# A change to a kernel

A Trainium2 kernel in raw Bass. Each change is traced through the code before it is run; then its result is given, and at the end why.

## The reference

~~~python
import numpy as np
import jax
import jax.numpy as jnp
def _softmax(x, axis=-1):
    return jax.nn.softmax(x, axis=axis)
def _gelu(x):
    return jax.nn.gelu(x, approximate=True)
def _silu(x):
    return jax.nn.silu(x)
def _sigmoid(x):
    return jax.nn.sigmoid(x)
def _layernorm(x, axis=-1, eps=1e-05):
    m = jnp.mean(x, axis=axis, keepdims=True)
    v = jnp.var(x, axis=axis, keepdims=True)
    return (x - m) / jnp.sqrt(v + eps)
def _scatter_add(tgt, idx, src, axis=0):
    return tgt.at[idx].add(src)
def _segment_sum(src, seg, n):
    return jax.ops.segment_sum(src, seg, n)
kernel_name = 'mk_recurrent_d1_jaxref_r4_087aae'
def setup_inputs(seed: int=0):
    np.random.seed(seed)
    _w = jnp.asarray
    def _L0_attn_setup():
        import jax, jax.numpy as jnp
        import numpy as np
        import math
        EPS_LN = 1e-05
        SCALE = 16.0
        def layer_norm(x, g):
            mean = jnp.mean(x, axis=-1, keepdims=True)
            var = jnp.var(x, axis=-1, keepdims=True)
            return (x - mean) * jax.lax.rsqrt(var + EPS_LN) * g
        def l2norm(t):
            n = jnp.linalg.norm(t, axis=-1, keepdims=True)
            return t / jnp.maximum(n, 1e-12)
        key = jax.random.key(seed)
        ks = jax.random.split(key, 4)
        b, n, dim, h, dh = (4, 512, 256, 8, 64)
        inner = h * dh
        x = jax.random.normal(ks[0], (b, n, dim), dtype=jnp.float32)
        Wq = jax.random.normal(ks[1], (dim, inner), dtype=jnp.float32) * dim ** (-0.5)
        Wkv = jax.random.normal(ks[2], (dim, 2 * dh), dtype=jnp.float32) * dim ** (-0.5)
        Wout = jax.random.normal(ks[3], (inner, dim), dtype=jnp.float32) * inner ** (-0.5)
        norm_g = jnp.ones((dim,), dtype=jnp.float32)
        out_norm_g = jnp.ones((dim,), dtype=jnp.float32)
        return {'x': x, 'norm_g': norm_g, 'Wq': Wq, 'Wkv': Wkv, 'Wout': Wout, 'out_norm_g': out_norm_g}
    _L0_attn_in = _L0_attn_setup()
    def _L0_ffn_setup():
        import jax, jax.numpy as jnp
        import numpy as np
        TOP_K = 2
        CAP_FACTOR = 1.25
        def _gelu(x):
            return 0.5 * x * (1.0 + jnp.tanh(jnp.sqrt(2.0 / jnp.pi) * (x + 0.044715 * x ** 3)))
        key = jax.random.key(seed)
        ks = jax.random.split(key, 6)
        B, S, D, F, E = (4, 512, 256, 1024, 8)
        return {'hidden_states': jax.random.normal(ks[0], (B, S, D), dtype=jnp.float32), 'wr': jax.random.normal(ks[1], (E, D), dtype=jnp.float32) * 0.02, 'w1': jax.random.normal(ks[2], (E, D, F), dtype=jnp.float32) * 0.02, 'b1': jnp.zeros((E, F), dtype=jnp.float32), 'w2': jax.random.normal(ks[3], (E, F, D), dtype=jnp.float32) * 0.02, 'b2': jnp.zeros((E, D), dtype=jnp.float32)}
    _L0_ffn_in = _L0_ffn_setup()
    _d = {'L0_attn_x': _L0_attn_in['x'], 'L0_attn_norm_g': _L0_attn_in['norm_g'], 'L0_attn_Wq': _L0_attn_in['Wq'], 'L0_attn_Wkv': _L0_attn_in['Wkv'], 'L0_attn_Wout': _L0_attn_in['Wout'], 'L0_attn_out_norm_g': _L0_attn_in['out_norm_g'], 'L0_ffn_wr': _L0_ffn_in['wr'], 'L0_ffn_w1': _L0_ffn_in['w1'], 'L0_ffn_b1': _L0_ffn_in['b1'], 'L0_ffn_w2': _L0_ffn_in['w2'], 'L0_ffn_b2': _L0_ffn_in['b2']}
    _x0 = _d['L0_attn_x']
    _d['L0_attn_x'] = jax.random.normal(jax.random.fold_in(jax.random.key(seed), 1), (4, 2048, 256), dtype=_x0.dtype)
    del _x0
    return _d
def reference(L0_attn_x, L0_attn_norm_g, L0_attn_Wq, L0_attn_Wkv, L0_attn_Wout, L0_attn_out_norm_g, L0_ffn_wr, L0_ffn_w1, L0_ffn_b1, L0_ffn_w2, L0_ffn_b2):
    def _L0_attn_ref(x, norm_g, Wq, Wkv, Wout, out_norm_g):
        import jax, jax.numpy as jnp
        import numpy as np
        import math
        EPS_LN = 1e-05
        SCALE = 16.0
        def layer_norm(x, g):
            mean = jnp.mean(x, axis=-1, keepdims=True)
            var = jnp.var(x, axis=-1, keepdims=True)
            return (x - mean) * jax.lax.rsqrt(var + EPS_LN) * g
        def l2norm(t):
            n = jnp.linalg.norm(t, axis=-1, keepdims=True)
            return t / jnp.maximum(n, 1e-12)
        b, n, dim = x.shape
        h = 8
        dh = Wkv.shape[-1] // 2
        xn = layer_norm(x, norm_g)
        q = xn @ Wq
        kv = xn @ Wkv
        k, v = (kv[..., :dh], kv[..., dh:])
        q = q.reshape(b, n, h, dh).transpose(0, 2, 1, 3)
        q = q * SCALE
        q = l2norm(q)
        k = l2norm(k)
        rs = math.sqrt(SCALE)
        q = q * rs
        k = k * rs
        sim = jnp.einsum('bhid,bjd->bhij', q, k)
        attn = jax.nn.softmax(sim.astype(jnp.float32), axis=-1).astype(sim.dtype)
        out = jnp.einsum('bhij,bjd->bhid', attn, v)
        out = out.transpose(0, 2, 1, 3).reshape(b, n, h * dh)
        out = out @ Wout
        return layer_norm(out, out_norm_g)
    def _L0_ffn_ref(hidden_states, wr, w1, b1, w2, b2):
        import jax, jax.numpy as jnp
        import numpy as np
        TOP_K = 2
        CAP_FACTOR = 1.25
        def _gelu(x):
            return 0.5 * x * (1.0 + jnp.tanh(jnp.sqrt(2.0 / jnp.pi) * (x + 0.044715 * x ** 3)))
        B, S, D = hidden_states.shape
        E = wr.shape[0]
        x = hidden_states.reshape(-1, D)
        T = x.shape[0]
        logits = x @ wr.T
        vals, idx = jax.lax.top_k(logits, TOP_K)
        sparse = jnp.full((T, E), -jnp.inf, dtype=logits.dtype)
        sparse = sparse.at[jnp.arange(T)[:, None], idx].set(vals)
        gating = jax.nn.softmax(sparse, axis=-1)
        cap = max(8, int(max(1, T * TOP_K // E) * CAP_FACTOR))
        mask = (idx[:, :, None] == jnp.arange(E)).any(axis=1)
        pos = jnp.cumsum(mask.astype(jnp.int32), axis=0) - 1
        keep = mask & (pos < cap)
        slot = jnp.where(keep, pos, cap)
        e_grid = jnp.broadcast_to(jnp.arange(E)[None, :], (T, E))
        t_grid = jnp.broadcast_to(jnp.arange(T)[:, None], (T, E))
        dispatch = jnp.full((E, cap + 1), T, dtype=jnp.int32)
        dispatch = dispatch.at[e_grid, slot].set(t_grid)[:, :cap]
        x_pad = jnp.concatenate([x, jnp.zeros((1, D), x.dtype)], axis=0)
        g_pad = jnp.concatenate([gating, jnp.zeros((1, E), gating.dtype)], axis=0)
        xg = x_pad[dispatch]
        h = _gelu(jnp.einsum('ecd,edf->ecf', xg, w1) + b1[:, None, :])
        y = jnp.einsum('ecf,efd->ecd', h, w2) + b2[:, None, :]
        g = g_pad[dispatch, jnp.arange(E)[:, None]]
        wy = y * g[..., None]
        out = jax.ops.segment_sum(wy.reshape(-1, D), dispatch.reshape(-1), num_segments=T + 1)[:T]
        return out.reshape(B, S, D)
    x = L0_attn_x
    xn = _layernorm(x, axis=-1)
    s = _L0_attn_ref(xn, L0_attn_norm_g, L0_attn_Wq, L0_attn_Wkv, L0_attn_Wout, L0_attn_out_norm_g)
    g = _silu(_L0_ffn_ref(xn, L0_ffn_wr, L0_ffn_w1, L0_ffn_b1, L0_ffn_w2, L0_ffn_b2))
    x = x + s * g
    return x
_drawn_inputs = setup_inputs
def setup_inputs(seed=0):
    import zlib
    import numpy as np
    out = dict(_drawn_inputs(seed))
    spreads = {'L0_attn_norm_g': (1.0, 0.583),
     'L0_attn_out_norm_g': (1.0, 0.6),
     'L0_ffn_b1': (0.0, 0.573),
     'L0_ffn_b2': (0.0, 0.1)}
    factors = {}
    for name, (base, spread) in spreads.items():
        noise = np.random.default_rng([zlib.crc32(name.encode()), seed]).standard_normal(out[name].shape)
        drawn = base * np.exp(spread * noise) if base else spread * noise
        out[name] = jnp.asarray(drawn.astype(out[name].dtype))
    for name, factor in factors.items():
        out[name] = (out[name] * factor).astype(out[name].dtype)
    return out
~~~

## The kernel

This version passes the check below. Parts that the changes do not touch are left out, as marked.

~~~python
from contextlib import ExitStack
import numpy as np
import concourse.bass as bass
from concourse import mybir
F32 = mybir.dt.float32
F16 = mybir.dt.float16
BF16 = mybir.dt.bfloat16
I32 = mybir.dt.int32
ALU = mybir.AluOpType
ACT = mybir.ActivationFunctionType
AX = mybir.AxisListType.X
P = 128
GT = 4
TOP_K = 2
# ... lines 15 to 21 left out
class Queue:
    def __init__(self, engine):
        self.engine, self.passed = engine, {}
    def wait_ge(self, sem, value):
        if value > self.passed.get(id(sem), 0):
            self.engine.wait_ge(sem, value)
            self.passed[id(sem)] = value
# ... lines 29 to 31 left out
    def at(self, slot):
        while self.now < slot:
            yield
# ... lines 35 to 39 left out
class Ring:
    def __init__(self, banks):
        self.banks = [(b, None) for b in banks]
    def take(self, sem, value):
        bank, free = self.banks.pop(0)
        self.banks.append((bank, (sem, value)))
        return bank, free
def build_program(nc, x, norm_g, Wq, Wkv, Wout, out_norm_g, wr, w1, b1, w2, b2, out):
    B, S, D = x.shape
# ... lines 49 to 51 left out
    E, _, F = w1.shape
    T = B * S
    NT = T // P
    GP = GT * P
    NG = NT // GT
    BG = S // GP
    KB = S // P
    DC = D // P
    FC = F // P
    IC = INNER // P
    CAP = max(8, int(max(1, T * TOP_K // E) * 1.25))
    CT = CAP // P
    ROWS = E * CAP
# ... lines 65 to 67 left out
    STEPS = H * NPAIR
    NSTEP = NG * STEPS
    NQ = CT // GT
    FG = E * NQ
    XG = 2 * BG - 1
    CUT = (XG + 1) * STEPS
    EARLY = (XG + 1) * GT
    assert DH == 64 and D == 256 and GP == BANK and CAP % GP == 0 and NT * E == BANK
    x_rows = x.rearrange("b s d -> (b s) d")
    out_rows = out.rearrange("b s d -> (b s) d")
    x_groups = x_rows.rearrange("(g j p) d -> g p j d", j=GT, p=P)
# ... lines 79 to 89 stand in the diff
    slots = [("pre", i, 0) for i in range(PRE)]
    def attention_slots(first, end):
# ... lines 92 to 95 left out
    for fg in range(FG + 1):
        if fg < FG:
            slots += [("hidden", fg, f) for f in range(FC)]
        if fg + 1 < FG:
# ... lines 100 to 104 left out
    place = {}
    for at, (kind, a, b) in enumerate(slots):
# ... lines 107 to 111 left out
    base = [place["scores", STEPS * g] for g in range(NG)]
    experts_at = place["turn", 0, 0]
# ... lines 114 to 128 left out
    C_AT = [base[XG + 1] + 20 + 13 * t if t < EARLY else O_AT[t] + 9 for t in range(NT)]
    C_ORDER = sorted(range(NT), key=lambda t: C_AT[t])
    C_SEQ = {t: i for i, t in enumerate(C_ORDER)}
    R_AT = S_AT[-1] + 12
    SCATTER_AT = R_AT + 44
# ... lines 134 to 141 left out
    with ExitStack() as ctx:
        def sb(name, shape, dt):
            return ctx.enter_context(nc.sbuf_tensor(name, shape, dt))
        def sem(name):
            return ctx.enter_context(nc.semaphore(name))
        def flat(buf, dt):
            names = " ".join("abcd"[:len(buf.shape) - 1])
            return buf[tuple([slice(None)] * len(buf.shape))].rearrange(f"p {names} -> p ({names})").bitcast(dt)
        def cut(row, i, shape):
            n = int(np.prod(shape))
            piece = row[:, i * n:(i + 1) * n]
            return piece if len(shape) == 1 else piece.rearrange("p (a b) -> p a b", a=shape[0])
# ... lines 154 to 159 left out
        ident16 = sb("ident16", [P, P], F16)
        identb = sb("identb", [P, P], BF16)
# ... lines 162 to 168 stand in the diff
        b1T = sb("b1T", [P, E * FC], F32)
        out_g = sb("out_g", [P, D], F32)
# ... lines 171 to 174 left out
        wo_hl = sb("wo_hl", [P, IC, 2 * D], BF16)
        raw = [sb(f"raw{i}", [P, 1024], F32) for i in range(2)]
        mean1 = sb("mean1", [P, NT, 2], F32)
        rstd = sb("rstd", [P, NG, 2, GT], F32)
        half_rstd = sb("half_rstd", [P, NT], F32)
        logits = sb("logits", [P, NT, E], F32)
# ... lines 181 to 192 stand in the diff
        k_small = sb("k_small", [P, 3, GT], F32)
        khl = sb("khl", [P, GT, 2, 2, DH], F16)
# ... lines 195 to 197 left out
        qhl = sb("qhl", [P, H, 2, DH], F16)
        xT = sb("xT", [P, 2 * DC, S], F16)
        kT = [sb(f"kT{i}", [P, 2, S], F16) for i in range(2)]
        vhl_row = [sb(f"vhl{i}", [P, KB * VW], BF16) for i in range(2)]
        vhl = [v[:, :].rearrange("p (k w) -> p k w", k=KB) for v in vhl_row]
        qT = [sb(f"qT{i}", [P, H, GP], F16) for i in range(2)]
# ... lines 204 to 210 left out
        h_f32 = [sb(f"h_f32{i}", [P, GP], F32)[:, :] for i in range(2)]
        PAIR = 2 * BANK
        arena = sb("arena", [P, 32 * 1024], mybir.dt.uint8)
        p_f32 = arena[:, 0:NP * PAIR * 4].bitcast(F32).rearrange("p (n c) -> p n c", n=NP)
        p_top = arena[:, 0:NP * PAIR * 4].bitcast(BF16).rearrange("p (n c t) -> p n c t", n=NP, t=2)
        p_lo = arena[:, NP * PAIR * 4:NP * PAIR * 6].bitcast(BF16).rearrange("p (n c) -> p n c", n=NP)
        h_hi = [arena[:, i * 8192:(i + 1) * 8192].bitcast(BF16).rearrange("p (f c) -> p f c", f=FC) for i in (0, 1)]
        h_lo = [arena[:, i * 8192:(i + 1) * 8192].bitcast(BF16).rearrange("p (f c) -> p f c", f=FC) for i in (2, 3)]
        w1_hi = [sb(f"w1_hi{i}", [P, DC, F], BF16) for i in range(2)]
        w1_lo = [sb(f"w1_lo{i}", [P, DC, F], BF16) for i in range(2)]
        w2_hl = [sb(f"w2_hl{i}", [P, FC, 2 * D], BF16) for i in range(2)]
        xg = [cut(flat(att[(XG + 1) % 2], F16), i, [GT, 2 * D]) for i in range(2)]
        yout = [cut(flat(att[XG % 2], F32), i, [GT, D]) for i in range(2)]
        xgT = [cut(flat(kT[1], F16), i, [2 * DC, GP]) for i in range(2)]
        b2_rows = [cut(flat(vhl_row[1], F32), i, [D]) for i in range(2)]
        y_got = [cut(flat(w1_lo[0], F32), i, [TOP_K, D]) for i in range(2)]
# ... lines 227 to 235 stand in the diff
        def xT_of(g):
            return xT[:, :, g * GP:(g + 1) * GP] if g < BG else xT_out[:, :, :]
        def work(buf, n):
            v = buf[:, :, :].rearrange("p a b -> p (a b)").bitcast(F32)
            return [v[:, i * 512:(i + 1) * 512].rearrange("p (t e) -> p t e", e=E) for i in range(n)]
# ... lines 241 to 243 left out
        iota_i = work(w2_hl[1], 4)[0].bitcast(I32)
        vecs = work(w2_hl[1], 4)[1].rearrange("p t e -> p (t e)")
        trash_v = work(w2_hl[1], 4)[2].rearrange("p t e -> p (t e)")
        m1, m2, best_key, dd, den, _, pk, kk = [vecs[:, i * NT:(i + 1) * NT] for i in range(8)]
        trash = [trash_v[:, k * NT:(k + 1) * NT] for k in range(TOP_K)]
        mask16 = work(w2_hl[1], 4)[3].bitcast(BF16).rearrange("p t e -> p (t e)")[:, 0:NT * E]
# ... lines 250 to 256 stand in the diff
        early_loaded = [sem(f"early_loaded{g}") for g in range(BG)]
        s_normed, s_hi, s_lo, s_turned, s_turned_copied, s_scored, s_logits = [sem(n) for n in (
            "s_normed", "s_hi", "s_lo", "s_turned", "s_turned_copied", "s_scored", "s_logits")]
        s_stored = [sem(f"s_stored{i}") for i in range(2)]
        xT_stored, xT_loaded, kv_projected, kv_copied = [sem(n) for n in (
            "xT_stored", "xT_loaded", "kv_projected", "kv_copied")]
        v_hi, v_split, k_sq, k_sum, k_var, k_rstd, k_scaled, k_hi, k_lo, k_turned, kT_copied = [
            sem(n) for n in ("v_hi", "v_split", "k_sq", "k_sum", "k_var", "k_rstd", "k_scaled", "k_hi", "k_lo",
                             "k_turned", "kT_copied")]
        q_projected, q_copied, q_squared, q_sum, q_var, q_rstd, q_scaled, q_hi, q_lo, q_turned, qT_copied = [
            sem(n) for n in ("q_projected", "q_copied", "q_squared", "q_sum", "q_var", "q_rstd", "q_scaled",
                             "q_hi", "q_lo", "q_turned", "qT_copied")]
        scored, exped, lowed, lowed_pool, weighed = [sem(n) for n in (
            "scored", "exped", "lowed", "lowed_pool", "weighed")]
        head_inv, divided = sem("head_inv"), sem("divided")
        o_lo, o_turned, oT_copied, o_projected, o_stat, o_aggr, o_var, o_rstd = [
            sem(n) for n in ("o_lo", "o_turned", "oT_copied", "o_projected", "o_stat", "o_aggr", "o_var", "o_rstd")]
        s_ready = sem("s_ready")
# ... lines 275 to 281 stand in the diff
            "xg_turned", "xgT_copied", "hidden", "gelued", "h_cast", "h_rest")]
        expert_out, y_done = sem("expert_out"), sem("y_done")
        y_stored = [sem(f"y_stored{i}") for i in range(2)]
        c_loaded = [sem(f"c_loaded{i}") for i in range(2)]
        y_gathered = [sem(f"y_gathered{i}") for i in range(2)]
        x_again_loaded = [sem(f"x_again_loaded{i}") for i in range(2)]
        out_stored = [sem(f"out_stored{i}") for i in range(2)]
        f_first, f_both, c_tanh, c_silu, c_times, c_added = [sem(n) for n in (
            "f_first", "f_both", "c_tanh", "c_silu", "c_times", "c_added")]
        NPIECE = 3 + 4 * E
        PIECE_AT = [1, 2, 7] + [W_AT[e] + 3 * k for e in range(E) for k in range(4)]
        parts_to = [2, 4, 5] + [6 + p for p in range(4 * E)]
# ... lines 294 to 328 left out
        def _(engine):
            pe, clock = Queue(engine), Clock()
            side = Ring(lent + side_banks)
            def small_transposes():
# ... lines 333 to 335 left out
                pe.wait_ge(pool_const, 2)
                for c in range(DC):
                    nc.tensor.transpose(bank[:, c * E:(c + 1) * E], wr_sb[:, c * P:(c + 1) * P], ident32[0:E, 0:E])
                nc.tensor.transpose(bank[:, 64:64 + E * FC], b1_sb[:, :],
                                    ident32[0:E * FC, 0:E * FC]).then_inc(small_turned, 1)
                yield
            def statistics(g):
                X = xT_of(g)
                for half in range(2):
                    yield from clock.at(S_AT[g] + 6 + half)
                    bank, free = side.take(s_turned_copied, 2 * g + half + 1)
                    where["xT", g, half] = bank
# ... lines 348 to 354 stand in the diff
                        for c in range(DC):
# ... lines 356 to 367 left out
                pe.wait_ge(wr_split, 3)
                for j in range(GT):
                    for kind, parts in ((0, 3), (1, 2)):
                        for c in range(DC):
                            at = j * 3 * E
                            t = nc.tensor.matmul(bank[:, at:at + parts * E], X[:, kind * DC + c, j * P:(j + 1) * P],
# ... lines 374 to 376 left out
                t.then_inc(s_scored, 1)
            def route():
                yield from clock.at(R_AT + 20)
                bank, free = side.take(routed, N_ROUTE["counted"])
# ... lines 381 to 387 stand in the diff
                nc.tensor.matmul(bank[:, :], upto[:, :], mask16, start=True, stop=True).then_inc(route_counted, 1)
            def await_xT(g):
                if g < BG:
                    pe.wait_ge(s_turned_copied, 2 * (g + 1))
                else:
                    pe.wait_ge(xT_loaded, 16 * (g - BG + 1))
            def prepare_kv(g):
                gi = g % BG
# ... lines 396 to 452 left out
            def project_out(t_id):
                g, j = divmod(t_id, GT)
                yield from clock.at(O_AT[t_id] + 3)
                bank, free = side.take(oT_copied, t_id + 1)
                where["oT", t_id] = bank
                if free:
                    pe.wait_ge(*free)
                pe.wait_ge(o_lo, t_id + 1)
                view = bank.bitcast(BF16)
                for k in range(2):
                    for c in range(IC):
                        cols = slice(c * P, (c + 1) * P)
                        part = o_rest[:, cols] if k else att_top[g % 2][:, j, cols, 1]
                        t = nc.tensor.transpose(view[:, (k * IC + c) * P:(k * IC + c + 1) * P], part, identb[:, :])
                t.then_inc(o_turned, 1)
                yield from clock.at(O_AT[t_id] + 5)
                bank, free = side.take(s_ready, t_id + 1)
                where["o", t_id] = bank
                if free:
                    pe.wait_ge(*free)
                pe.wait_ge(oT_copied, t_id + 1)
                pe.wait_ge(weights_lo, parts_to[2])
                n = 0
                for kind, at in ((0, 0), (0, D), (IC, 0)):
                    for c in range(IC):
                        t = nc.tensor.matmul(bank[:, 0:D], oT[:, kind + c, :], wo_hl[:, c, at:at + D],
                                             start=(n == 0), stop=(n == 3 * IC - 1))
                        n += 1
                t.then_inc(o_projected, 1)
            def scores(n):
# ... lines 483 to 485 left out
                pe.wait_ge(kT_copied, BG * b + 2 * pr // GT + 1)
                if n == CUT:
                    pe.wait_ge(gelued, FG * FC)
# ... lines 489 to 496 left out
            def weigh(n):
# ... lines 498 to 501 left out
                pe.wait_ge(v_split, BG * b + 2 * pr // GT + 1)
                if n == CUT:
                    pe.wait_ge(y_done, FG * GT)
# ... lines 505 to 521 left out
                        t = nc.tensor.matmul(bank[:, at:at + DH + 1], p_lo[:, s, cols], V[:, kb, 0:DH + 1],
                                             start=False, stop=(kb == KB - 1), skip_group_check=True)
# ... lines 524 to 530 stand in the diff
                    pe.wait_ge(*free)
                    view = bank.bitcast(F16)
                    n = 0
                    for k in range(2 * DC):
                        for j in range(2):
                            t = nc.tensor.transpose(view[:, n * P:(n + 1) * P],
                                                    xg[i][:, 2 * half + j, k * P:(k + 1) * P], ident16[:, :])
                            n += 1
                    t.then_inc(xg_turned, 1)
            def first_layer(fg, f):
                e, k = fg // NQ, fg * FC + f
# ... lines 542 to 553 left out
                t.then_inc(hidden, 1)
            def second_layer(fg, j):
                e, k = fg // NQ, fg * GT + j
                bank = acc_banks[j % 2]
                pe.wait_ge(h_rest, FC * (fg + 1))
# ... lines 559 to 590 left out
        def _(engine):
# ... lines 592 to 594 left out
            def small_copies():
                bank = where["small"]
                act.wait_ge(small_turned, 1)
                cast(wrT[:, :, :], bank[:, 0:DC * E].rearrange("p (c n) -> p c n", c=DC)).then_inc(small_copied, 1)
                cast(b1T[:, :], bank[:, 64:64 + E * FC]).then_inc(small_copied, 1)
                yield
            def weights(p):
                yield from clock.at(PIECE_AT[p] + 1)
                if p >= 3:
                    e = (p - 3) // 4
                    act.wait_ge(routed, N_ROUTE["all"])
                    act.wait_ge(expert_out, GT * NQ * (e - 1))
# ... lines 607 to 613 left out
            def statistics(g):
# ... lines 615 to 618 left out
                act.wait_ge(s_stored[i], 16 * (g // 2))
                cast(s_hl[i][:, :, 0, :], x_of(g)[:, :, :]).then_inc(s_hi, 1)
                for half in range(2):
                    yield from clock.at(S_AT[g] + 6 + half)
                    act.wait_ge(s_turned, 2 * g + half + 1)
                    if g >= BG:
                        act.wait_ge(s_scored, g)
                        act.wait_ge(xT_stored, 16 * (g - BG))
# ... lines 627 to 633 left out
            def prepare_kv(g):
# ... lines 635 to 645 left out
                act.wait_ge(scored, STEPS * BG * (b - 1))
                if b == 3:
                    act.wait_ge(hidden, FG * FC)
# ... lines 649 to 671 left out
            def project_out(t_id):
                yield from clock.at(O_AT[t_id] + 3)
                act.wait_ge(o_turned, t_id + 1)
                act.wait_ge(o_projected, t_id)
                cast(oT[:, :, :], where["oT", t_id].bitcast(BF16).rearrange(
                    "p (k c) -> p k c", k=2 * IC)).then_inc(oT_copied, 1)
            def combine(t_id):
                i = C_SEQ[t_id]
                f, w = c_work[i % 2][:, 0:D], c_work[i % 2][:, D:2 * D]
                yield from clock.at(C_AT[t_id] + 4)
                act.wait_ge(y_gathered[i % 2], 16 * TOP_K * (i // 2 + 1))
                act.wait_ge(routed, N_ROUTE["all"])
                act.wait_ge(c_added, i - 1)
                nc.scalar.activation(f, y_got[i % 2][:, 0, :], ACT.Copy,
                                     scale=gate[0][:, t_id:t_id + 1]).then_inc(f_first, 1)
                yield from clock.at(C_AT[t_id] + 6)
                act.wait_ge(f_both, i + 1)
                nc.scalar.activation(w, f, ACT.Tanh, scale=0.5).then_inc(c_tanh, 1)
            def exponent(n):
# ... lines 691 to 697 stand in the diff
                nc.scalar.activation(p_f32[:, n % NP, :], pairs[n % 2][:, :], ACT.Exp).then_inc(exped, 1)
            def copy_turned(fg):
                act.wait_ge(scored, CUT)
                act.wait_ge(hidden, FC * (fg - 1))
                for half in range(2):
                    act.wait_ge(xg_turned, 2 * fg + half + 1)
                    cast(xgT[fg % 2][:, :, half * 2 * P:(half + 1) * 2 * P],
                         where["xgT", fg, half].bitcast(F16).rearrange("p (k c) -> p k c", k=2 * DC)
                         ).then_inc(xgT_copied, 1)
            def gelu(fg, f):
                e, k = fg // NQ, fg * FC + f
                act.wait_ge(hidden, k + 1)
                act.wait_ge(h_rest, k - 1)
                act.wait_ge(small_copied, 2)
                nc.scalar.activation(h_f32[k % 2], lent[k % 4], ACT.Gelu_apprx_tanh,
                                     bias=b1T[:, e * FC + f:e * FC + f + 1]).then_inc(gelued, 1)
# ... lines 714 to 716 left out
                cast(h_hi[fg % 2][:, f, :], h_f32[k % 2]).then_inc(h_cast, 1)
            def main(kind, a, b):
# ... lines 719 to 723 left out
                elif kind == "hidden":
                    gelu(a, b)
            clock.run(slots, main, [small_copies()] + [weights(p) for p in range(NPIECE)] + [
                statistics(g) for g in range(NG)] + [route()] + [prepare_kv(g) for g in range(NG)] + [
                prepare_q(t) for t in range(NT)] + [project_out(t) for t in range(NT)] + [
                combine(t) for t in C_ORDER])
        @block.vector
        def _(engine):
# ... lines 732 to 738 stand in the diff
                nc.vector.tensor_copy(identb[:, :], ident32[:, :]).then_inc(dve_const, 1)
                yield from clock.at(1)
                dve.wait_ge(small_copied, 1)
                nc.vector.tensor_copy(wr_parts[:, :, 0, :], wrT[:, :, :]).then_inc(wr_split, 1)
                for k in range(2):
                    dve.wait_ge(wr_split, k + 1)
                    nc.vector.tensor_tensor(wrT[:, :, :], wrT[:, :, :], wr_parts[:, :, k, :],
                                            ALU.subtract).then_inc(wr_left, 1)
                    dve.wait_ge(wr_left, k + 1)
                    nc.vector.tensor_copy(wr_parts[:, :, k + 1, :], wrT[:, :, :]).then_inc(wr_split, 1)
# ... lines 749 to 759 left out
            def statistics(g):
# ... lines 761 to 764 left out
                else:
                    dve.wait_ge(s_loaded, 16 * (g - BG + 1))
# ... lines 767 to 790 left out
                dve.wait_ge(s_scored, g + 1)
                nc.vector.tensor_reduce(logits[:, g * GT:(g + 1) * GT, :], where["logits", g][:, 0:GT * 3 * E].rearrange(
                    "p (j k e) -> p j e k", j=GT, k=3), AX, ALU.add).then_inc(s_logits, 1)
            def route():
# ... lines 795 to 803 left out
                dve.wait_ge(s_logits, NG)
# ... lines 805 to 908 left out
            def prepare_kv(g):
# ... lines 910 to 916 left out
                if b >= 2:
                    dve.wait_ge(weighed, STEPS * BG * (b - 1))
                if b == 3:
                    dve.wait_ge(y_done, FG * GT)
# ... lines 921 to 956 left out
            def project_out(t_id):
                g, j = divmod(t_id, GT)
                s = t_id % 3
                yield from clock.at(O_AT[t_id] + 1)
                dve.wait_ge(divided, H * (g + 1))
                dve.wait_ge(o_turned, t_id)
                nc.vector.tensor_tensor(o_rest[:, :], att[g % 2][:, j, :, :].rearrange("p h d -> p (h d)"),
                                        att_top[g % 2][:, j, :, 1], ALU.subtract).then_inc(o_lo, 1)
                yield from clock.at(O_AT[t_id] + 5)
                o = where["o", t_id][:, 0:D]
                dve.wait_ge(o_projected, t_id + 1)
                nc.vector.bn_stats(o_small[:, 0:6], o).then_inc(o_stat, 1)
                dve.wait_ge(o_stat, t_id + 1)
                nc.vector.bn_aggr(o_small[:, 8:10], o_small[:, 0:6]).then_inc(o_aggr, 1)
                dve.wait_ge(o_aggr, t_id + 1)
                dve.wait_ge(o_rstd, t_id)
                nc.vector.tensor_scalar(o_small[:, 10:11], o_small[:, 9:10], 4.0, 4.0 * EPS, ALU.mult,
                                        ALU.add).then_inc(o_var, 1)
                dve.wait_ge(params_loaded, 64)
                if t_id >= 3:
                    if t_id - 3 < EARLY:
                        dve.wait_ge(s_moved[s], 16 * ((t_id - 3) // 3 + 1))
                    else:
                        dve.wait_ge(c_times, C_SEQ[t_id - 3] + 1)
                nc.vector.scalar_tensor_tensor(out=s_rows[s][:, :], in0=o, scalar=o_small[:, 8:9], in1=out_g[:, :],
                                               op0=ALU.subtract, op1=ALU.mult).then_inc(s_ready, 1)
            def combine(t_id):
                i = C_SEQ[t_id]
                f, w = c_work[i % 2][:, 0:D], c_work[i % 2][:, D:2 * D]
                s = c_rows[t_id % 2] if t_id < EARLY else s_rows[t_id % 3][:, :]
                yield from clock.at(C_AT[t_id] + 5)
                dve.wait_ge(f_first, i + 1)
                nc.vector.scalar_tensor_tensor(out=f, in0=y_got[i % 2][:, 1, :], scalar=gate[1][:, t_id:t_id + 1],
                                               in1=f, op0=ALU.mult, op1=ALU.add).then_inc(f_both, 1)
                yield from clock.at(C_AT[t_id] + 7)
                dve.wait_ge(c_tanh, i + 1)
                nc.vector.scalar_tensor_tensor(out=w, in0=w, scalar=1.0, in1=f, op0=ALU.add,
                                               op1=ALU.mult).then_inc(c_silu, 1)
                if t_id < EARLY:
                    dve.wait_ge(c_loaded[t_id % 2], 16 * (t_id // 2 + 1))
                dve.wait_ge(s_ready, t_id + 1)
                dve.wait_ge(o_rstd, t_id + 1)
                dve.wait_ge(c_silu, i + 1)
                nc.vector.scalar_tensor_tensor(out=w, in0=w, scalar=half_rstd[:, t_id:t_id + 1], in1=s, op0=ALU.mult,
                                               op1=ALU.mult).then_inc(c_times, 1)
            def divide(hh):
# ... lines 1003 to 1008 left out
                if h == 0:
                    dve.wait_ge(o_turned, GT * (g - 1))
                    dve.wait_ge(s_hi, BG)
                    if g == XG + 1:
                        dve.wait_ge(xg_turned, 2 * FG)
                    if g == XG + 2:
                        for i in range(2):
                            dve.wait_ge(y_stored[i], 16 * FG // 2)
# ... lines 1017 to 1028 left out
            def sum_rows(fg, j):
# ... lines 1030 to 1033 left out
                dve.wait_ge(o_turned, EARLY)
# ... lines 1035 to 1045 left out
            clock.run(slots, main, [constants()] + [weights(p) for p in range(NPIECE)] + [
                statistics(g) for g in reversed(range(NG))] + [route()] + [prepare_kv(g) for g in range(NG)] + [
                prepare_q(t) for t in range(NT)] + [divide(hh) for hh in range(NG * H)] + [
                project_out(t) for t in range(NT)] + [combine(t) for t in C_ORDER])
        @block.gpsimd
        def _(engine):
            pool, clock = Queue(engine), Clock()
            def constants():
                nc.gpsimd.memset(ident32[:, :], 0.0).then_inc(pool_const, 1)
                pool.wait_ge(pool_const, 1)
                nc.gpsimd.affine_select(out=ident32[:, :], in_=ident32[:, :], compare_op=ALU.not_equal, fill=1.0,
                                        base=0, pattern=[[-1, P]], channel_multiplier=1).then_inc(pool_const, 1)
                nc.gpsimd.memset(upto[:, :], 1.0).then_inc(pool_const, 1)
# ... lines 1059 to 1065 stand in the diff
            def statistics(g):
                yield from clock.at(S_AT[g])
                pool.wait_ge(dve_const, 1)
# ... lines 1069 to 1071 left out
            def route():
                yield from clock.at(R_AT)
                nc.gpsimd.iota(iota_i, [[0, NT], [-1, E]], base=E, channel_multiplier=0).then_inc(route_iota, 1)
                pool.wait_ge(routed, N_ROUTE["prefer"])
                nc.gpsimd.iota(iota_i, [[0, NT], [CAP, E]], base=0, channel_multiplier=0).then_inc(route_iota, 1)
                ii = iota_i.rearrange("p t e -> p (t e)")[:, 0:NT]
                yield
                for k in range(TOP_K):
                    pool.wait_ge(routed, N_ROUTE["trash0"] if k else N_ROUTE["base_row"])
                    nc.gpsimd.iota(ii, [[P, NT]], base=ROWS + k * T, channel_multiplier=1).then_inc(route_iota, 1)
# ... lines 1082 to 1092 stand in the diff
                power(k_small[:, 2, :], k_small[:, 1, :], GT).then_inc(k_rstd, 1)
            def prepare_q(t_id):
# ... lines 1095 to 1097 left out
            def project_out(t_id):
                yield from clock.at(O_AT[t_id] + 6)
                pool.wait_ge(o_var, t_id + 1)
                power(half_rstd[:, t_id:t_id + 1], o_small[:, 10:11], 1).then_inc(o_rstd, 1)
            def combine(t_id):
                i = C_SEQ[t_id]
                yield from clock.at(C_AT[t_id])
                pool.wait_ge(f_both, i - 1)
                pool.wait_ge(expert_out, FG * GT)
                pool.wait_ge(routed, N_ROUTE["all"])
                for k in range(2):
                    pool.wait_ge(y_stored[k], 16 * FG // 2)
                for k in range(TOP_K):
                    nc.gpsimd.indirect_dma_start(
                        y_got[i % 2][:, k, :], None, expert_rows,
                        bass.IndirectOffsetOnAxis(gather_from[k][:, t_id:t_id + 1], 0)).then_inc(y_gathered[i % 2], 16)
                yield from clock.at(C_AT[t_id] + 8)
                pool.wait_ge(c_times, i + 1)
                pool.wait_ge(x_again_loaded[i % 2], 16 * (i // 2 + 1))
# ... lines 1117 to 1136 stand in the diff
                nc.gpsimd.tensor_tensor(p_lo[:, n % NP, :], p_f32[:, n % NP, :], p_top[:, n % NP, :, 1],
                                        ALU.subtract).then_inc(lowed_pool, 1)
            def main(kind, a, b):
                if kind == "att" and a is not None and on_pool(a):
# ... lines 1141 to 1147 stand in the diff
            def parameters():
                nc.sync.dma_start(g_cols[:, :], norm_g.rearrange("(c p) -> p c", p=P),
                                  allow_slow_non_contiguous=True).then_inc(params_loaded, 16)
                nc.sync.dma_start(wr_sb[:, :], wr).then_inc(params_loaded, 16)
# ... lines 1152 to 1160 stand in the diff
                    sp.wait_ge(weights_lo, parts_to[p - 2])
                src = piece_source(p)
                nc.sync.dma_start(raw[p % 2][:, 0:piece_width(p)].rearrange("p (a b) -> p a b", b=src.shape[2]),
                                  src).then_inc(raw_loaded[p % 2], 16)
            def bias(e):
                yield from clock.at(max(W_AT[e], place["weigh", CUT - 1] + 1))
                sp.wait_ge(weighed, CUT)
                sp.wait_ge(y_done, GT * NQ * (e - 1))
                nc.sync.dma_start(b2_rows[e % 2], b2[e].partition_broadcast(P)).then_inc(b2_loaded[e % 2], 16)
            def statistics(g):
                if g < BG:
                    nc.sync.dma_start(x_of(g), x_groups[g]).then_inc(early_loaded[g], 16)
                else:
                    yield from clock.at(S_AT[g] - 4)
                    if g > BG:
                        sp.wait_ge(s_lo, g)
                    nc.sync.dma_start(x_of(g)[:, :, :], x_groups[g]).then_inc(s_loaded, 16)
                yield from clock.at(S_AT[g] + 6)
                sp.wait_ge(s_lo, g + 1)
                nc.sync.dma_start(xn_groups[g], s_hl[g % 2][:, :, :, :].rearrange("p j k d -> p j (k d)")
                                  ).then_inc(s_stored[g % 2], 16)
                if g >= BG:
                    yield from clock.at(S_AT[g] + 8)
                    sp.wait_ge(s_turned_copied, 2 * (g + 1))
                    nc.sync.dma_start(xT_rows[g], xT_out[:, :, :]).then_inc(xT_stored, 16)
            def prepare_kv(g):
                if g < BG:
                    return
                gi = g % BG
                yield from clock.at(KV_AT[g] - 3)
                sp.wait_ge(xT_stored, 16 * (g - BG + 1))
                sp.wait_ge(q_projected, GT * (g - BG + 1))
# ... lines 1193 to 1203 stand in the diff
                    sp.wait_ge(s_ready, t_id + 1)
                    nc.sync.dma_start(attn_tiles[t_id], s_rows[t_id % 3][:, :]).then_inc(s_moved[t_id % 3], 16)
            def store_rows(fg):
                e, q = divmod(fg, NQ)
                yield from clock.at(place["second", fg, GT - 1] + 1)
                sp.wait_ge(y_done, GT * (fg + 1))
                nc.sync.dma_start(expert_tiles[e, :, q * GT:(q + 1) * GT, :], yout[fg % 2]
                                  ).then_inc(y_stored[fg % 2], 16)
            def combine(t_id):
                i = C_SEQ[t_id]
                yield from clock.at(C_AT[t_id])
                sp.wait_ge(expert_out, FG * GT)
                if t_id < EARLY:
                    sp.wait_ge(s_moved[t_id % 3], 16 * (t_id // 3 + 1))
                    if t_id >= 2:
                        sp.wait_ge(c_times, C_SEQ[t_id - 2] + 1)
                    nc.sync.dma_start(c_rows[t_id % 2], attn_tiles[t_id]).then_inc(c_loaded[t_id % 2], 16)
                sp.wait_ge(c_added, i - 1)
                nc.sync.dma_start(x_again[i % 2], x_tiles[t_id]).then_inc(x_again_loaded[i % 2], 16)
                yield from clock.at(C_AT[t_id] + 9)
                sp.wait_ge(c_added, i + 1)
                nc.sync.dma_start(out_tiles[t_id], res[i % 2]).then_inc(out_stored[i % 2], 16)
            def main(kind, a, b):
# ... lines 1227 to 1233 stand in the diff
_INS = ["L0_attn_x", "L0_attn_norm_g", "L0_attn_Wq", "L0_attn_Wkv", "L0_attn_Wout", "L0_attn_out_norm_g",
        "L0_ffn_wr", "L0_ffn_w1", "L0_ffn_b1", "L0_ffn_w2", "L0_ffn_b2"]
def kernel(**inputs):
# ... lines 1237 to 1240 left out
    for name in _INS:
        a = np.ascontiguousarray(inputs[name])
        arrays[f"in_{name}"] = a
        args.append(nc.dram_tensor(f"in_{name}", a.shape, mybir.dt.from_np(a.dtype), kind="ExternalInput").ap())
# ... lines 1245 to 1249 left out
~~~

## The check

Each version is built for the chip and then run in the instruction-level simulator with its race detector on. The run must end, and the outputs must be finite and agree with the reference within bounds. A version can fail by a data race, a semaphore race, a deadlock, NaN or inf, wrong values, a read of memory that it has not written, or a refusal by the build. The simulator fills memory that was never written with NaN and refuses most reads of bytes that still belong to an earlier tile. The race detector takes semaphore waits and drains, with what follows from them, as order. Queue order serves between TensorE's matmuls and transposes, except in the row-tile case below; on another engine it does not order a compute instruction's write after an earlier compute instruction's read, whatever the distance. It also counts as data races, when nothing orders them, two engines on one PSUM bank and 32-partition quadrant, reads included; two matmuls from different row tiles of one tiling mode into one bank and quadrant; and two Pool instructions in which different Q7 cores both read or both write the same 16 partitions, the cores being counted from each operand's start partition. A wait on an engine's compute instruction covers its earlier compute instructions. Most reads of SBUF or PSUM bytes last written under another tensor's name are refused, padding included.

## Change 1, to the kernel above

~~~diff
--- before.py
+++ after.py
@@ -79,11 +79,13 @@
     x_tiles = x_rows.rearrange("(t p) d -> t p d", p=P)
     out_tiles = out_rows.rearrange("(t p) d -> t p d", p=P)
     xn_rows = nc.dram_tensor("xn_rows", [T, 2 * D], F16).ap()
-    slot_token = nc.dram_tensor("slot_token", [ROWS + TOP_K * T, 1], I32).ap()
+    routed_rows = nc.dram_tensor("routed_rows", [ROWS + TOP_K * T, 2 * D], F16).ap()
     expert_rows = nc.dram_tensor("expert_rows", [ROWS, D], F32).ap()
     attn_rows = nc.dram_tensor("attn_rows", [EARLY * P, D], F32).ap()
     xT_rows = nc.dram_tensor("xT_rows", [NG, P, 2 * DC, GP], F16).ap()
     xn_groups = xn_rows.rearrange("(g j p) d -> g p j d", j=GT, p=P)
+    xn_tiles = xn_rows.rearrange("(t p) d -> t p d", p=P)
+    routed_tiles = routed_rows[0:ROWS, :].rearrange("(e p j) d -> e p j d", p=P, j=CT)
     expert_tiles = expert_rows.rearrange("(e p j) d -> e p j d", p=P, j=CT)
     attn_tiles = attn_rows.rearrange("(t p) d -> t p d", p=P)
     PRE, POST = 33, 48
@@ -162,7 +164,6 @@
         upto = sb("upto", [P, P], BF16)
         onesb = sb("onesb", [P, P], BF16)
         minus_half = sb("minus_half", [P, H], F32)
-        token_id = sb("token_id", [P, NT], I32)
         g_cols = sb("g_cols", [P, DC], F32)
         wrT = sb("wrT", [P, DC, E], F32)
         wr_parts = sb("wr_parts", [P, DC, 3, E], BF16)
@@ -181,12 +182,12 @@
         gate = [sb(f"gate{k}", [P, NT], F32) for k in range(TOP_K)]
         scatter_to = [sb(f"scatter_to{k}", [P, NT], I32) for k in range(TOP_K)]
         gather_from = [sb(f"gather_from{k}", [P, NT], I32) for k in range(TOP_K)]
-        slot_ids = sb("slot_ids", [P, E, CT], I32)
         s_xin = sb("s_xin", [P, GT, D], F32)
         s_hl = [sb(f"s_hl{i}", [P, GT, 2, D], F16) for i in range(2)]
         bn_s = sb("bn_s", [P, GT, 6], F32)
         var_s = sb("var_s", [P, 3, GT], F32)
         xT_out = sb("xT_out", [P, 2 * DC, GP], F16)
+        moving = [cut(flat(xT_out, F16), i, [2 * D]) for i in range(4)]
         c_work = [sb(f"c_work{i}", [P, 2 * D], F32) for i in range(2)]
         kv_f = sb("kv_f", [P, GT, W], F32)
         k_n = sb("k_n", [P, GT, DH], F32)
@@ -227,9 +228,9 @@
         x_again = [cut(flat(w1_lo[1], F32), i, [D]) for i in range(2)]
         res = [cut(flat(w1_lo[1], F32), 2 + i, [D]) for i in range(2)]
         early_x = [cut(flat(att[g // 2], F32), g % 2, [GT, D]) for g in range(BG)]
-        start_f32, start_i32 = arena[:, 0:6144].bitcast(F32), arena[:, 6144:8192].bitcast(I32)
+        start_f32 = arena[:, 0:6144].bitcast(F32)
         wr_sb, b1_sb = start_f32[0:E, 0:D], start_f32[0:E * FC, D:D + P]
-        zero_ids = start_i32[:, 0:ROWS // P]
+        zero_row = arena[0:1, 6144:8192].bitcast(F16)[:, 0:2 * D]
         att_top = [flat(a, BF16).rearrange("p (j c t) -> p j c t", j=GT, t=2) for a in att]
         def x_of(g):
             return early_x[g] if g < BG else s_xin
@@ -250,7 +251,7 @@
         params_loaded, pool_const, dve_const = sem("params_loaded"), sem("pool_const"), sem("dve_const")
         small_turned, small_copied = sem("small_turned"), sem("small_copied")
         raw_loaded = [sem(f"raw_loaded{i}") for i in range(2)]
-        wr_split, wr_left = sem("wr_split"), sem("wr_left")
+        wr_split, wr_left, zero_made = sem("wr_split"), sem("wr_left"), sem("zero_made")
         weights_hi, weights_lo = sem("weights_hi"), sem("weights_lo")
         s_loaded, s_stat, s_aggr, s_var, s_inv, s_var2, s_rstd = [sem(n) for n in (
             "s_loaded", "s_stat", "s_aggr", "s_var", "s_inv", "s_var2", "s_rstd")]
@@ -275,7 +276,8 @@
         s_moved = [sem(f"s_moved{i}") for i in range(3)]
         routed, route_iota, route_exp, route_counted = [sem(n) for n in (
             "routed", "route_iota", "route_exp", "route_counted")]
-        ids_scattered, ids_zeroed, ids_loaded = sem("ids_scattered"), sem("ids_zeroed"), sem("ids_loaded")
+        row_zeroed = sem("row_zeroed")
+        rows_loaded, rows_scattered = [[sem(f"{n}{i}") for i in range(4)] for n in ("rows_loaded", "rows_scattered")]
         b2_loaded = [sem(f"b2_loaded{i}") for i in range(2)]
         x_gathered = [sem(f"x_gathered{i}") for i in range(2)]
         xg_turned, xgT_copied, hidden, gelued, h_cast, h_rest = [sem(n) for n in (
@@ -348,7 +350,7 @@
                     if free:
                         pe.wait_ge(*free)
                     pe.wait_ge(s_lo, g + 1)
-                    pe.wait_ge(dve_const, 5)
+                    pe.wait_ge(dve_const, 4)
                     view = bank.bitcast(F16)
                     n = 0
                     for k in range(2):
@@ -381,7 +383,7 @@
                 where["route"] = bank
                 if free:
                     pe.wait_ge(*free)
-                pe.wait_ge(dve_const, 5)
+                pe.wait_ge(dve_const, 4)
                 pe.wait_ge(routed, N_ROUTE["mask"])
                 nc.tensor.matmul(bank[:, :], onesb[:, :], mask16, start=True, stop=True).then_inc(route_counted, 1)
                 pe.wait_ge(routed, N_ROUTE["total"])
@@ -524,7 +526,7 @@
                 t.then_inc(weighed, 1)
             def turn_gathered(fg):
                 i = fg % 2
-                pe.wait_ge(x_gathered[i], 16 * GT * (fg // 2 + 1))
+                pe.wait_ge(x_gathered[i], 16 * (fg // 2 + 1))
                 for half in range(2):
                     bank, free = side.take(xgT_copied, 2 * fg + half + 1)
                     where["xgT", fg, half] = bank
@@ -691,7 +693,7 @@
                 act.wait_ge(scored, n + 1)
                 if n == 0:
                     act.wait_ge(small_turned, 1)
-                    act.wait_ge(ids_zeroed, 16)
+                    act.wait_ge(row_zeroed, 16)
                 if n == CUT:
                     act.wait_ge(expert_out, FG * GT)
                 act.wait_ge(weighed, n - NP + 1)
@@ -732,7 +734,7 @@
             dve, clock = Queue(engine), Clock()
             def constants():
                 nc.vector.memset(minus_half[:, :], -0.5).then_inc(dve_const, 1)
-                nc.vector.memset(zero_ids[:, :], 0).then_inc(dve_const, 1)
+                nc.vector.memset(zero_row, 0.0).then_inc(zero_made, 1)
                 nc.vector.memset(onesb[:, :], 1.0).then_inc(dve_const, 1)
                 dve.wait_ge(pool_const, 2)
                 nc.vector.tensor_copy(ident16[:, :], ident32[:, :]).then_inc(dve_const, 1)
@@ -1059,7 +1061,6 @@
                 pool.wait_ge(pool_const, 3)
                 nc.gpsimd.affine_select(out=upto[:, :], in_=upto[:, :], compare_op=ALU.is_ge, fill=0.0, base=0,
                                         pattern=[[1, P]], channel_multiplier=-1).then_inc(pool_const, 1)
-                nc.gpsimd.iota(token_id[:, :], [[P, NT]], base=0, channel_multiplier=1).then_inc(pool_const, 1)
                 yield
             def power(o, i, n):
                 return nc.gpsimd.tensor_tensor(o, i, minus_half[:, 0:n], ALU.pow)
@@ -1082,11 +1083,12 @@
                 for t in range(NT):
                     yield from clock.at(SCATTER_AT + 2 * t)
                     pool.wait_ge(routed, N_ROUTE["all"])
-                    pool.wait_ge(ids_zeroed, 16)
+                    pool.wait_ge(row_zeroed, 16)
+                    pool.wait_ge(rows_loaded[t % 4], 16 * (t // 4 + 1))
                     for k in range(TOP_K):
                         nc.gpsimd.indirect_dma_start(
-                            slot_token, bass.IndirectOffsetOnAxis(scatter_to[k][:, t:t + 1], 0),
-                            token_id[:, t:t + 1], None).then_inc(ids_scattered, 16)
+                            routed_rows, bass.IndirectOffsetOnAxis(scatter_to[k][:, t:t + 1], 0),
+                            moving[t % 4], None).then_inc(rows_scattered[t % 4], 16)
             def prepare_kv(g):
                 yield from clock.at(KV_AT[g] + 1)
                 pool.wait_ge(k_var, g + 1)
@@ -1117,20 +1119,6 @@
                 pool.wait_ge(out_stored[i % 2], 16 * (i // 2))
                 nc.gpsimd.tensor_tensor(res[i % 2], c_work[i % 2][:, D:2 * D], x_again[i % 2],
                                         ALU.add).then_inc(c_added, 1)
-            def gather(fg):
-                i = fg % 2
-                yield from clock.at(experts_at if fg < 2 else place["hidden", fg - 2, FC - 1])
-                pool.wait_ge(ids_loaded, 16)
-                for k in range(2):
-                    pool.wait_ge(s_stored[k], 16 * NG // 2)
-                pool.wait_ge(o_turned, XG * GT)
-                pool.wait_ge(xg_turned, 2 * (fg - 1))
-                e, q = divmod(fg, NQ)
-                for j in range(GT):
-                    nc.gpsimd.indirect_dma_start(
-                        xg[i][:, j, :], None, xn_rows,
-                        bass.IndirectOffsetOnAxis(slot_ids[:, e, q * GT + j:q * GT + j + 1], 0)
-                    ).then_inc(x_gathered[i], 16)
             def low(n):
                 pool.wait_ge(exped, n + 1)
                 pool.wait_ge(weighed, n - NP + 1)
@@ -1141,7 +1129,7 @@
                     low(a)
             clock.run(slots, main, [constants()] + [statistics(g) for g in reversed(range(NG))] + [route()] + [
                 prepare_kv(g) for g in range(NG)] + [prepare_q(t) for t in range(NT)] + [
-                project_out(t) for t in range(NT)] + [combine(t) for t in C_ORDER] + [gather(fg) for fg in range(FG)])
+                project_out(t) for t in range(NT)] + [combine(t) for t in C_ORDER])
         @block.sync
         def _(engine):
             sp, clock = Queue(engine), Clock()
@@ -1152,9 +1140,8 @@
                 nc.sync.dma_start(b1_sb[:, :], b1.rearrange("e (f p) -> (e f) p", p=P)).then_inc(params_loaded, 16)
                 nc.sync.dma_start(out_g[:, :], out_norm_g.partition_broadcast(P)).then_inc(params_loaded, 16)
                 yield from clock.at(8)
-                sp.wait_ge(dve_const, 2)
-                nc.sync.dma_start(slot_token[0:ROWS, :].rearrange("(p j) o -> p (j o)", p=P),
-                                  zero_ids[:, :]).then_inc(ids_zeroed, 16)
+                sp.wait_ge(zero_made, 1)
+                nc.sync.dma_start(routed_rows[0:1, :], zero_row).then_inc(row_zeroed, 16)
             def weights(p):
                 yield from clock.at(PIECE_AT[p] - 3)
                 if p >= 2:
@@ -1193,11 +1180,23 @@
                 sp.wait_ge(kv_projected, g)
                 sp.wait_ge(s_scored, g - BG + 1)
                 nc.sync.dma_start(xT[:, :, gi * GP:(gi + 1) * GP], xT_rows[g]).then_inc(xT_loaded, 16)
-            def load_ids():
-                yield from clock.at(SCATTER_AT + 2 * NT)
-                sp.wait_ge(ids_scattered, 16 * NT * TOP_K)
-                nc.sync.dma_start(slot_ids[:, :, :], slot_token[0:ROWS, :].rearrange(
-                    "(e p j) o -> p e (j o)", p=P, j=CT)).then_inc(ids_loaded, 16)
+            def move_rows(t):
+                i = t % 4
+                yield from clock.at(SCATTER_AT + 2 * t - 6)
+                sp.wait_ge(xT_stored, 16 * (NG - BG))
+                for k in range(2):
+                    sp.wait_ge(s_stored[k], 16 * NG // 2)
+                sp.wait_ge(s_scored, NG)
+                sp.wait_ge(rows_scattered[i], 16 * TOP_K * (t // 4))
+                nc.sync.dma_start(moving[i], xn_tiles[t]).then_inc(rows_loaded[i], 16)
+            def load_routed(fg):
+                e, q = divmod(fg, NQ)
+                yield from clock.at(experts_at if fg < 2 else place["hidden", fg - 2, FC - 1])
+                for i in range(4):
+                    sp.wait_ge(rows_scattered[i], 16 * TOP_K * NT // 4)
+                sp.wait_ge(o_turned, XG * GT)
+                sp.wait_ge(xg_turned, 2 * (fg - 1))
+                nc.sync.dma_start(xg[fg % 2], routed_tiles[e, :, q * GT:(q + 1) * GT, :]).then_inc(x_gathered[fg % 2], 16)
             def project_out(t_id):
                 yield from clock.at(O_AT[t_id] + 9)
                 if t_id < EARLY:
@@ -1227,7 +1226,7 @@
                 pass
             clock.run(slots, main, [statistics(g) for g in range(NG)] + [parameters()] + [
                 weights(p) for p in range(NPIECE)] + [bias(e) for e in range(E)] + [prepare_kv(g) for g in range(NG)] + [
-                load_ids()] + [project_out(t) for t in range(NT)] + [store_rows(fg) for fg in range(FG)] + [
+                move_rows(t) for t in range(NT)] + [load_routed(fg) for fg in range(FG)] + [project_out(t) for t in range(NT)] + [store_rows(fg) for fg in range(FG)] + [
                 combine(t) for t in C_ORDER])
             for i in range(2):
                 sp.wait_ge(out_stored[i], 16 * NT // 2)
~~~

### Trace

1. The hunks, in order.
   - DRAM: `slot_token` is replaced by `routed_rows` [ROWS + 2T, 512] F16. Views `xn_tiles` and `routed_tiles` are added.
   - SBUF: `token_id` and `slot_ids` go. `moving` is four pieces of `xT_out`.
   - `zero_ids` becomes `zero_row`, one partition of `arena`.
   - Semaphores: `zero_made`, `row_zeroed`, `rows_loaded[4]` and `rows_scattered[4]` come in; `ids_scattered`, `ids_zeroed` and `ids_loaded` go.
   - PE: two `dve_const` waits drop from 5 to 4. `turn_gathered` waits `16 * (fg // 2 + 1)`.
   - ACT: `exponent(0)` waits `row_zeroed`.
   - DVE: the zero memset now increments `zero_made`.
   - Pool: the token iota goes, the scatter moves whole rows, and `gather` is removed.
   - SP: the zero store covers row 0 only; `load_ids` becomes `move_rows(t)` and `load_routed(fg)`.

2. Sizes. T = 8192, NT = 64, E = 8, CAP = int(2048 * 1.25) = 2560, CT = 20, ROWS = 20480, NQ = 5, FG = 40, NG = 16, BG = 4, XG = 7. `xT_out` holds 4*512*2 = 4096 bytes per partition. Four `moving` pieces of 512 F16 take 4 * 1024 = 4096 bytes, which fits exactly. They carry the name `xT_out`, so no foreign name arises. SBUF use shrinks.

3. Constants. Does `dve_const` still reach 4? The remaining increments are `minus_half`, `onesb`, `ident16` and `identb`, four in all. The last is `identb`, so waits of 4 cover both identities and `onesb`. Pool waits `dve_const, 1`, which is `minus_half`, still first. `pool_const` now ends at 4; the printed waits on it are 1, 2 and 3. Whether a left-out line waits for 5 is not shown. `upto` is complete before the routing matmul, because Pool's later `route_iota` stands behind it and DVE's `routed` chain follows those iotas.

4. The zero row. `arena[0:1, 6144:8192].bitcast(F16)[:, 0:2 * D]` is 1024 bytes on partition 0. DVE writes it with `.then_inc(zero_made, 1)`, SP waits `zero_made, 1`, then the DMA reads it and posts `row_zeroed` 16. Could the exponentials overwrite it in flight? `exponent(0)` has `act.wait_ge(row_zeroed, 16)` before the first write to `p_f32`, and later exponents follow on ACT. The scatter also waits `row_zeroed, 16`, so a token scattered to row 0 lands after the zero. That closes.

5. First `move_rows` trips. Is `xT_out` free for t = 0? Its readers are the DMA to `xT_rows` and the router matmuls. `sp.wait_ge(xT_stored, 16 * (NG - BG))` is 192, all twelve stores. `sp.wait_ge(s_scored, NG)` covers PE's last read, and PE read what ACT wrote. Source rows in `xn_rows` are complete by `s_stored[k]` at 128 each, eight groups per parity. This closes.

6. Reuse of `moving`. For t = 0 to 3 the `rows_scattered[i]` wait is for 0. For t = 4, SP waits `rows_scattered[0]` at 32, both scatters of t = 0. For t = 31, i = 3, the value is 32*7 = 224, and for t = 63 it is 32*15 = 480. Pool waits `rows_loaded[0]` at 16 for t = 0, 32 for t = 4, and `rows_loaded[3]` at 256 for t = 63. Can a mixed count satisfy a wait? The Trainium skill on DMA ("Why a DMA increments its semaphore by 16 and not by 1") warns about DMAs in flight sharing a semaphore. Load t + 4 is issued only after both scatters of t completed, and each wait asks for the full total of all increments issued so far. No partial count can pass.

7. Does the exchange deadlock? SP at slot `SCATTER_AT + 2t - 6` needs scatter t - 4, which Pool issues at `SCATTER_AT + 2t - 8`, an earlier slot. Pool at `SCATTER_AT + 2t` needs load t, issued six slots earlier. The clock positions run forwards and no cycle appears in the printed lines.

8. Order among scatters. Real destinations are distinct routed slots, and trash rows start at `ROWS + k * T` with one row per token, so no row is named twice. The index arithmetic for real slots is left out but unchanged. `load_routed` waits all four `rows_scattered` at 16*2*16 = 512, the full total.

9. The expert buffer. `load_routed(0)` writes `xg[0]`, `load_routed(1)` writes `xg[1]`. For fg = 2, `sp.wait_ge(xg_turned, 2 * (fg - 1))` is 2, both halves of fg = 0, so `xg[0]` has been read. fg = 39 asks for 76, which includes fg = 37. PE's wait is 16 for fg = 0, 16 for fg = 1, and 320 for fg = 38. One DMA per tile now, so the factor GT is rightly gone. The `o_turned, XG * GT` wait (28) for the aliased `att` buffer moved to SP with the load. Shapes agree: [128, 4, 512] on both sides.

10. Who writes the bytes that `load_routed` reads? The old start-up store filled all ROWS of `slot_token` with 0, so an unfilled slot gathered token 0, a finite row. The new store is `nc.sync.dma_start(routed_rows[0:1, :], zero_row)`: one row. The other writers are the scatters. They carry T * TOP_K = 16384 rows at most into real slots, and any token over capacity goes to trash. ROWS is 20480, so at least 20480 - 16384 - 1 = 4095 rows below ROWS are never written, whatever the routing.

11. Are those rows read? For fg = 0 the view `(e p j) d` takes rows p*20 + j with j = 0..3, so p = 127 reads rows 2540 to 2543 of expert 0. Only an expert with more than 2540 assigned tokens fills these. For fg = 4, j = 16..19, p = 127 reads 2556 to 2559. Over fg = 0..39 every row of every expert is loaded. There is no mask and no count in `routed_tiles[e, :, q * GT:(q + 1) * GT, :]`. At least 4095 unwritten rows are therefore read, some of them very likely already in fg = 0, since the mean load is 2048.

12. Would it be harmless if those expert rows are never gathered? Arithmetically, transposed slots become columns and stay in their own rows of `expert_rows`. However, the load itself reads never-written DRAM, NaN in the simulator, and passes it to the PE transposes, first layer and Gelu. The check rejects reads of unwritten memory and NaN on the way. The load meets it first.

13. Weighing. The rotation of `moving`, the counts, the aliases and the zero row close. The certain fault is the read of `routed_rows` rows that neither scatter nor zero store wrote. It is met in the DMA of `load_routed`, before any arithmetic, so a read of unwritten memory is the forecast; NaN reported from the later arithmetic is the nearest alternative.

Verdict before the run: it reads memory that it has not written, or goes out of bounds (chance of passing: 7 in 100).

### Result

The version produced NaN or inf.

~~~text
NonfiniteError: routed_rows has 65536 nan elements, 25%
~~~

## Trying a fix

Steps 10 and 11 found this. The 65536 NaN elements are 128 rows of 512, a quarter of the 262144 elements that one `load_routed` DMA reads from `routed_rows`. The repair tried here zeroes all ROWS, and, with the zeros in `arena`, both `row_zeroed` waits count every store.

~~~diff
--- before.py
+++ after.py
@@ -231,5 +231,5 @@
         start_f32 = arena[:, 0:6144].bitcast(F32)
         wr_sb, b1_sb = start_f32[0:E, 0:D], start_f32[0:E * FC, D:D + P]
-        zero_row = arena[0:1, 6144:8192].bitcast(F16)[:, 0:2 * D]
+        zero_rows = arena[:, 6144:6144 + CT * 4 * D].bitcast(F16).rearrange("p (j d) -> p j d", j=CT)
         att_top = [flat(a, BF16).rearrange("p (j c t) -> p j c t", j=GT, t=2) for a in att]
         def x_of(g):
@@ -694,5 +694,5 @@
                 if n == 0:
                     act.wait_ge(small_turned, 1)
-                    act.wait_ge(row_zeroed, 16)
+                    act.wait_ge(row_zeroed, 16 * E)
                 if n == CUT:
                     act.wait_ge(expert_out, FG * GT)
@@ -735,5 +735,5 @@
             def constants():
                 nc.vector.memset(minus_half[:, :], -0.5).then_inc(dve_const, 1)
-                nc.vector.memset(zero_row, 0.0).then_inc(zero_made, 1)
+                nc.vector.memset(zero_rows, 0.0).then_inc(zero_made, 1)
                 nc.vector.memset(onesb[:, :], 1.0).then_inc(dve_const, 1)
                 dve.wait_ge(pool_const, 2)
@@ -1084,5 +1084,5 @@
                     yield from clock.at(SCATTER_AT + 2 * t)
                     pool.wait_ge(routed, N_ROUTE["all"])
-                    pool.wait_ge(row_zeroed, 16)
+                    pool.wait_ge(row_zeroed, 16 * E)
                     pool.wait_ge(rows_loaded[t % 4], 16 * (t // 4 + 1))
                     for k in range(TOP_K):
@@ -1142,5 +1142,6 @@
                 yield from clock.at(8)
                 sp.wait_ge(zero_made, 1)
-                nc.sync.dma_start(routed_rows[0:1, :], zero_row).then_inc(row_zeroed, 16)
+                for e in range(E):
+                    nc.sync.dma_start(routed_tiles[e, :, :, :], zero_rows).then_inc(row_zeroed, 16)
             def weights(p):
                 yield from clock.at(PIECE_AT[p] - 3)
~~~

Eight stores of 128 * 20 rows cover all 20480 rows, and both waits ask for the full 128, so scatters and exponentials follow every store. The zeros take bytes 6144 to 26624 of `arena`, inside its 32768 and beyond `start_f32`. The new risk is an early user of those bytes in a left-out line, or a race that the NaN hid. The printed writers of `p_f32` and `p_lo` come after `exponent(0)`, so a pass is likely. Chance of passing: 84 in 100.

The patched version passed the check.

The run confirms that zeroing all ROWS before the scatters ends the NaN; the patched version was not run on a chip. The patch cures the fault and keeps the scatter of whole rows. It gives up the one-row store: eight stores now move 20480 rows, and `exponent(0)` waits for all of them because their source lies in `arena`. A zero source outside `arena` would spare that wait.

## Why change 1 failed

A dense load needs every row that it names to have been written first. The rule comes from the check text: the simulator fills never-written memory with NaN. Before the change, an empty slot held index 0 by the start-up store, so its gather fetched token 0, a finite row.

On a chip those rows may hold leftovers. Their results would land in `expert_rows` slots that should not be gathered. The Trainium skill's page on TensorE gives a transpose as `in.T @ identity`; whether a leftover NaN would reach neighbouring columns was not run, so the harm is unclear.

The trace in hindsight. Steps 10 and 11 decided it, and they hold.

Step 13 ranked the refused read first and kept NaN "reported from the later arithmetic" as "the nearest alternative". The run reported NaN, so that ranking was wrong; the NaN stood in `routed_rows` itself, and the cause is the one that step named.

Step 12's claim that bad slots "stay in their own rows" rests on a guess about how a transpose treats NaN. Whether any wait still asks `pool_const` for 5, which step 3 leaves open, and step 8's slot indices rest on left-out lines. The patch changes neither, and its pass settles the doubts of steps 3 and 8 for the simulator only. It feeds no unwritten row to a transpose, so step 12's guess stays open.

To carry over. When an index table with a default entry is replaced by scattering the data itself, check that the initialising store and the scatters together write every row the later dense load reads, whatever the indices turn out to be; a store to one row is not enough.
